# A change to a kernel

A Trainium2 kernel in raw Bass. Each change is traced through the code before it is run; then its result is given, and at the end why.

## The inputs

From the reference program:

~~~python
kernel_name = 'mk_metaformer_d1_conv_nchw256_r4_d8863b'
~~~

The reference program's inputs, by name, type and shape:

~~~text
x: float32 [16, 64, 56, 56]
L0_conv_weight: float32 [64, 64, 3, 3]
L0_conv_bias: float32 [64]
L0_ffn_W_gat: float32 [64, 16]
L0_ffn_att_src: float32 [4, 4]
L0_ffn_att_dst: float32 [4, 4]
L0_ffn_b_gat: float32 [16]
L0_ffn_ln_gamma: float32 [16]
L0_ffn_ln_beta: float32 [16]
L0_ffn_W1: float32 [4, 64, 128]
L0_ffn_b1: float32 [4, 128]
L0_ffn_W2: float32 [4, 128, 64]
L0_ffn_b2: float32 [4, 64]
L0_ffn_edge_index: int32 [2, 262144]
~~~

## The kernel

This version passes the check below. Parts that the changes do not touch are left out, as marked.

~~~python
from contextlib import ExitStack, contextmanager
import concourse.bass as bass
from concourse import mybir
F32 = mybir.dt.float32
BF16 = mybir.dt.bfloat16
I32 = mybir.dt.int32
U32 = mybir.dt.uint32
U16 = mybir.dt.uint16
ALU = mybir.AluOpType
ACT = mybir.ActivationFunctionType
AX = mybir.AxisListType
P = 128
B, CH, HGT, WID = 16, 64, 56, 56
HALF_ROWS = HGT // 2
HALF = HALF_ROWS * WID
CHUNKS = 4
CHUNK = HALF // CHUNKS
CHUNK_ROWS = HALF_ROWS // CHUNKS
TAPS = 9
M = B * HGT * WID
TOK = 112
TOK_TILES = HALF // TOK
# ... lines 23 to 34 left out
ECOLS = EDGES // P
HEADS, DIM = 4, 4
FEAT = HEADS * DIM
ROW = FEAT + 2 * HEADS
VALS = FEAT + HEADS
BLK = 1024
BLK_BITS, LO_BITS = 10, 7
HI = BLK // P
NB = M // BLK
NQ = M // P
SORT_TILES = 64
SG = ECOLS // SORT_TILES
STEP = 32
RUN = 4
RUN_BITS = 2
FIELDS = 4
RUN_COLS = -(-((P * SORT_TILES + NB * (RUN - 1)) // RUN) // P)
SLOT_COLS = RUN_COLS * RUN
U = 4
UNIT_RUN_BITS = 7
UG = 4
G = UG * U
# ... lines 57 to 79 left out
def hold(eng, sem, value, turns):
    eng.wait_ge(sem, value)
    eng.sem_inc(turns, 1)
@contextmanager
def rolled(eng, start, stop, sig, per_trip):
    first = sig.value
# ... lines 86 to 90 left out
def build(nc, x, conv_w, conv_b, w_gat, att_src, att_dst, b_gat, ln_g, ln_b, w1, b1, w2, b2, edges, out):
    ctx = ExitStack()
    with ctx:
        def sb(name, shape, dt=F32):
            return ctx.enter_context(nc.sbuf_tensor(name, shape, dt))
        def sems(names):
            return {n: ctx.enter_context(nc.semaphore(n)) for n in names.split()}
# ... lines 98 to 101 left out
        x1_d = dram("x1_d", [B * CHUNKS, P, CHUNK])
        t_d = dram("t_d", [B * CHUNKS, P, CHUNK])
# ... lines 104 to 116 left out
        eps_c = sb("eps_c", [P, 1])
        eps_t = sb("eps_t", [P, 1])
        scratch_i = sb("scratch_i", [P, P], I32)
        cbias = sb("cbias", [P, 1])
        proj = sb("proj", [P, 2, ROW])
# ... lines 122 to 130 left out
        A = ctx.enter_context(nc.psum_tensor("A", [P, 4, 512], F32))
        C = ctx.enter_context(nc.psum_tensor("C", [P, 4, 512], F32))
        with ExitStack() as ph:
            def tb(name, shape, dt=F32):
                return ph.enter_context(nc.sbuf_tensor(name, shape, dt))
# ... lines 136 to 138 left out
            cw_t = tb("cw_t", [P, TAPS, P], BF16)
            src = tb("src", [P, ECOLS], I32)
            dst = tb("dst", [P, ECOLS], I32)
            X, D = [], []
# ... lines 143 to 146 left out
            Q = [tb(f"Q{k}", [P, HALF_ROWS + 2, WID + 2], BF16) for k in range(2)]
            dev = tb("dev", [TOK, TOK_TILES, 2])
            rstd = tb("rstd", [TOK, TOK_TILES, 2])
            rows = tb("rows", [TOK, TOK_TILES, 2 * ROW])
# ... lines 151 to 156 left out
            rec = tb("rec", [P, ECOLS // STEP, FIELDS, STEP], BF16)
# ... lines 158 to 201 left out
            sent = [ctx.enter_context(nc.semaphore(f"sent{k}")) for k in range(2)]
# ... lines 203 to 212 left out
            def _(sp):
# ... lines 214 to 216 left out
                for h in range(2):
# ... lines 218 to 220 left out
                    sp.dma_start(proj[a:a + CH, h, 0:FEAT], w_gat).then_inc(s["weights_loaded"], 16)
                    sp.dma_start(w1s[a:a + CH], w1.rearrange("e d f -> d e f")).then_inc(s["weights_loaded"], 16)
                for k, v in enumerate((b_gat, ln_g, ln_b)):
                    sp.dma_start(vecs[:, k, :], v.rearrange("(k f) -> k f", k=1).broadcast_to([P, FEAT])).then_inc(s["weights_loaded"], 16)
                for k, v in enumerate((att_src, att_dst)):
                    sp.dma_start(att[:, k, :], v.rearrange("(k h) d -> k (h d)", k=1).broadcast_to([P, FEAT])).then_inc(s["weights_loaded"], 16)
# ... lines 227 to 232 left out
                def load_x(b, k):
                    for h in range(2):
                        sp.dma_start(X[k][h * CH:(h + 1) * CH].rearrange("p c n -> p (c n)"), pixels(x, b, h)).then_inc(s[f"x_loaded{k}"], 16)
                def store_normed(i, k, more):
                    hold(sp, s["normed"], i * 2 + k + 1, s["sp_turns"])
                    for h in range(2):
                        sp.dma_start(xn_img[i * 2 + k, h], D[k][h * CH:(h + 1) * CH].rearrange("p c n -> p (c n)")).then_inc(s[f"xn_stored{k}"], 16)
# ... lines 240 to 247 left out
                for k in range(2):
                    store_normed(B // 2 - 1, k, False)
                for k in range(2):
                    sp.wait_ge(s[f"xn_stored{k}"], B // 2 * 32)
# ... lines 252 to 254 left out
                def store_q(i, k, more):
                    hold(sp, s["quantised"], i * 2 + k + 1, s["sp_turns"])
                    sp.dma_start(xq_flat[:, i * 2 + k], Fq[k]).then_inc(s[f"q_stored{k}"], 16)
                    if more:
# ... lines 259 to 261 left out
                with sp.Fori(0, QCHUNKS // 2 - 1) as i:
# ... lines 263 to 266 left out
                for k in range(2):
                    sp.wait_ge(s[f"q_stored{k}"], (QCHUNKS + 1 - k) // 2 * 16)
                def load_c(b, k):
                    for h in range(2):
                        r = 0 if h == 0 else HALF_ROWS - 1
# ... lines 272 to 296 stand in the diff
                sp.wait_ge(s["rows_stored"], B * 32)
                sp.wait_ge(s["blk_stored"], 16)
            @block.gpsimd
            def _(pool):
                step = Signal(s["pstep"])
# ... lines 302 to 316 left out
                link(pool, pool.memset(eps_c[:], 1e-6), step)
                link(pool, pool.memset(eps_t[:], 1e-5), step)
# ... lines 319 to 337 left out
                n = TILES * FIELDS // 8
# ... lines 339 to 341 left out
                with pool.Fori(0, SG // 2) as i:
                    for k in range(2):
                        hold(pool, s["group_slots"], i * 2 + k + 1, s["pool_turns"])
                        hold(pool, s["group_out"], i * 2 + k + 1, s["pool_turns"])
                        for c in range(RUN_COLS):
                            pool.indirect_dma_start(edge_d, bass.IndirectOffsetOnAxis(ap=slots[:, k, c:c + 1], axis=0),
                                                    run_slots[:, k, c * RUN:(c + 1) * RUN, :].rearrange("p c v -> p (c v)"), None).then_inc(sent[k], 16)
                for k in range(2):
                    pool.wait_ge(sent[k], SG // 2 * RUN_COLS * 16)
            def mean_of(pe, src_t, done):
# ... lines 352 to 361 stand in the diff
                for j in range(TOK_TILES):
                    for h in range(2):
                        mm = pe.matmul(A[h * CH:(h + 1) * CH, j // 4, (j % 4) * TOK:(j % 4 + 1) * TOK],
                                       rstd[:, j, h:h + 1].broadcast_to([TOK, CH]), ident[0:TOK, 0:TOK], start=True, stop=True)
                mm.then_inc(done, 1)
            @block.tensor
            def _(pe):
                pe.wait_ge(s["const_ready"], 1)
                pe.wait_ge(s["counted"], 1)
                n = NB * SG // 4
                for k in range(4):
                    pe.matmul(A[:, k, 0:n], below[:], flat_count[:, k * n:(k + 1) * n], start=True, stop=True)
                    mm = pe.matmul(C[:, k, 0:n], ones[:], flat_count[:, k * n:(k + 1) * n], start=True, stop=True)
                mm.then_inc(s["prefix_ready"], 1)
                pe.wait_ge(s["w_blocks"], 1)
                for t in range(TAPS):
                    mm = pe.transpose(C[:].bitcast(BF16)[:, t // 4, (t % 4) * P:(t % 4 + 1) * P], cw_bd[:, t, :], ident_h[:])
                mm.then_inc(s["w_turned"], 1)
                pe.wait_ge(s["w_ready"], 1)
                def sort_step(g, k, j):
                    if j == 0 and not (isinstance(g, int) and g < 2):
                        pe.wait_ge(s["group_out"], g - 1)
                    pe.wait_ge(s["spread_steps"], g * 2 + j + 1)
                    fields = wide_rec[:, j].rearrange("p v c t -> p (v c) t")
                    for t in range(STEP):
                        mm = pe.matmul(C[:, k, 0:FIELDS * SLOT_COLS], hot_lo[:, j, :, t], fields[:, :, t],
                                       start=(j == 0 and t == 0), stop=(j == 1 and t == STEP - 1))
                    mm.then_inc(s["step_sums"], 1)
                def norm_pair(i):
                    for k in range(2):
                        b = i * 2 + k
                        if not (isinstance(b, int) and b == 0):
                            pe.wait_ge(s["normed"], b)
                        pe.wait_ge(s[f"x_loaded{k}"], i * 32 + 32)
                        mean_of(pe, X[k], s["mean_ready"])
                        pe.wait_ge(s["squared"], b + 1)
                        variance_of(pe, s["var_ready"])
                        pe.wait_ge(s["rstd_ready"], b + 1)
                        spread_rstd(pe, s["rstd_spread"])
                norm_pair(0)
                with pe.Fori(1, B // 2) as i:
                    norm_pair(i)
                for k in range(2):
                    for j in range(2):
                        sort_step(k, k, j)
                with pe.Fori(1, SG // 4) as i:
# ... lines 408 to 437 stand in the diff
                act.wait_ge(s["blocks_ready"], 1)
                act.dma_start(blk_d.rearrange("(p k) -> p k", p=P), unit_blk_i[:]).then_inc(s["blk_stored"], 16)
                def group_out(i, k):
                    act.wait_ge(s["step_sums"], i * 4 + k * 2 + 2)
                    if not (isinstance(i, int) and i == 0):
                        act.wait_ge(sent[k], i * (RUN_COLS * 16))
# ... lines 444 to 450 stand in the diff
                        act.activation(S[:], D[k], ACT.Square).then_inc(s["squared"], 1)
                        act.wait_ge(s["var_ready"], i * 2 + k + 1)
                        deviations(eps_c, s["deviated"])
                for k in range(2):
                    group_out(0, k)
# ... lines 456 to 476 stand in the diff
                def L(instr):
                    link(dve, instr, step)
                dve.wait_ge(s["edges_loaded"], 32)
                field_i = run[:].bitcast(I32)
                L(dve.tensor_scalar(field_i, dst[:], BLK_BITS, None, ALU.arith_shift_right))
                L(dve.tensor_copy(blk_h[:], field_i))
                for b in range(NB):
                    L(dve.tensor_scalar(mask_h[:], blk_h[:], float(b), None, ALU.is_equal))
                    L(dve.tensor_reduce(count[:, b, :], mask_h[:].rearrange("p (g t) -> p g t", g=SG), AX.X, ALU.add))
                dve.engine_nop().then_inc(s["counted"], 1)
                by_step = field_i.rearrange("p (n t) -> p n t", t=STEP)
                L(dve.tensor_scalar(field_i, src[:], 8, None, ALU.arith_shift_right))
                L(dve.tensor_copy(rec[:, :, 0, :], by_step))
                L(dve.tensor_scalar(field_i, src[:], 255, None, ALU.bitwise_and))
                L(dve.tensor_copy(rec[:, :, 1, :], by_step))
                L(dve.tensor_scalar(field_i, dst[:], P - 1, None, ALU.bitwise_and))
                L(dve.tensor_copy(rec[:, :, 2, :], by_step))
                L(dve.tensor_scalar(field_i, dst[:], LO_BITS, HI - 1, ALU.arith_shift_right, ALU.bitwise_and))
                L(dve.tensor_scalar(rec[:, :, 3, :], by_step, 1.0, None, ALU.add))
# ... lines 496 to 520 left out
                L(dve.tensor_tensor(shift_g[:, :, 0:NB].rearrange("p g b -> p b g"), before,
                                    start_b[:].rearrange("p (b k) -> p b k", k=1).broadcast_to([P, NB, SG]), ALU.add))
                L(dve.tensor_scalar(shift_g[:, :, NB], lane[:, 0:SG], float(P * RUN_COLS), float(P * PLACES), ALU.mult, ALU.add))
                L(dve.tensor_copy(runs_g[:, :, 0:NB], runs.rearrange("p b g -> p g b")))
                L(dve.memset(runs_g[:, :, NB:BLKS], 0.0))
                L(dve.tensor_tensor_scan(local[:].rearrange("p g b -> p (g b)"), keep[:].rearrange("p g b -> p (g b)"),
                                         runs_g.rearrange("p g b -> p (g b)"), 0.0, ALU.mult, ALU.add))
# ... lines 528 to 531 left out
                L(dve.tensor_scalar(before, local[:, :, 0:NB].rearrange("p g b -> p b g"), float(RUN), -1.0, ALU.mult, ALU.add))
                L(dve.tensor_tensor(banks(flat_before), banks(flat_before), A[:, :, 0:n], ALU.add))
                L(dve.tensor_copy(jump[:, :, 0:1], before[:, :, 0:1]))
                L(dve.tensor_tensor(jump[:, :, 1:SG], before[:, :, 1:SG], before[:, :, 0:SG - 1], ALU.subtract))
                L(dve.tensor_tensor(jump[:, :, 1:SG], jump[:, :, 1:SG], count[:, :, 0:SG - 1], ALU.subtract))
                L(dve.memset(pos[:], 0.0))
                def rank(b):
                    L(dve.tensor_scalar(mask_h[:], blk_h[:], lane[:, bass.ds(b, 1)], None, ALU.is_equal))
                    L(dve.tensor_copy(inj[:].rearrange("p (g t) -> p g t", g=SG)[:, :, 0], jump[:, bass.ds(b, 1), :].rearrange("p k g -> p (k g)")))
# ... lines 541 to 547 stand in the diff
                    cols = bass.ds((g * 2 + j) * STEP, STEP)
                    def over(v, n):
# ... lines 550 to 557 stand in the diff
                    L(dve.tensor_tensor(reached[:], local[:, here, :].broadcast_to([P, RUN_COLS, BLKS]),
                                        run_no[:].rearrange("p (c k) -> p c k", k=1).broadcast_to([P, RUN_COLS, BLKS]), ALU.is_le))
                    L(dve.tensor_tensor(reached[:], reached[:], delta[:, here, :].broadcast_to([P, RUN_COLS, BLKS]), ALU.mult))
                    L(dve.tensor_reduce(place[:], reached[:], AX.X, ALU.add))
                    L(dve.tensor_tensor(place_i[:], place[:], run_no[:], ALU.add))
                    L(dve.tensor_scalar(place_p[:], place_i[:], P - 1, None, ALU.bitwise_and))
                    L(dve.tensor_scalar(place_i[:], place_i[:], LO_BITS, None, ALU.arith_shift_right))
                    if not (isinstance(i, int) and i == 0):
                        dve.wait_ge(sent[k], i * (RUN_COLS * 16))
                    dve.scalar_tensor_tensor(out=slots[:, k, :].bitcast(I32), in0=place_p[:], scalar=float(ALL_PLACES), in1=place_i[:],
                                             op0=ALU.mult, op1=ALU.add).then_inc(s["group_slots"], 1)
                SORT_LINKS = 2 * 2 + 6
                def quantise(vals, whole, quant, n):
                    def wide(v):
                        return v.rearrange("p (n k) -> p n k", k=1).broadcast_to([P, n, GROUP])
                    L(dve.tensor_reduce(gmax[:, 0:n], vals, AX.X, ALU.max, apply_absolute_value=True))
                    L(dve.tensor_scalar(gmax[:, 0:n], gmax[:, 0:n], TINY, None, ALU.max))
                    L(dve.tensor_scalar(gscale[:, 0:n].bitcast(I32), gmax[:, 0:n].bitcast(I32), EXP_BITS, None, ALU.bitwise_and))
                    L(dve.tensor_scalar(ginv[:, 0:n].bitcast(I32), gscale[:, 0:n].bitcast(I32), -1.0, float(INV_BITS), ALU.mult, ALU.add))
                    L(dve.tensor_scalar(ginv[:, 0:n], ginv[:, 0:n], 128.0, None, ALU.mult))
                    L(dve.tensor_scalar(gscale[:, 0:n], gscale[:, 0:n], 1.0 / 128.0, None, ALU.mult))
                    L(dve.tensor_tensor(vals, vals, wide(ginv[:, 0:n]), ALU.mult))
# ... lines 580 to 600 left out
                dve.tensor_copy(cw_t[:, 8], C[:].bitcast(BF16)[:, 2, 0:P]).then_inc(s["w_ready"], 1)
                per_image = NB // B
                def scale(t, done):
# ... lines 604 to 606 left out
                    dve.tensor_tensor(flat[:, split:HALF], flat[:, split:HALF], A[:, 3, 0:HALF - split], ALU.mult).then_inc(done, 1)
                def norm_pair(i):
                    for k in range(2):
# ... lines 610 to 613 left out
                        dve.tensor_tensor(D[k], X[k], A[:, :, 0:CHUNK], ALU.subtract).then_inc(s["centred"], 1)
                        rank(b * per_image)
                        dve.wait_ge(s["deviated"], b + 1)
                        dve.reciprocal(rstd[:], dev[:]).then_inc(s["rstd_ready"], 1)
                        rank(b * per_image + 1)
                        dve.wait_ge(s["rstd_spread"], b + 1)
                        scale(D[k], s["normed"])
# ... lines 621 to 623 left out
                with rolled(dve, 1, B // 2, step, 2 * (1 + per_image * 4)) as i:
                    norm_pair(i)
                for r in range(B * per_image, NB):
# ... lines 627 to 633 left out
                L(dve.scalar_tensor_tensor(out=slot_col, in0=rest_i, scalar=float(RUN), in1=slot_i, op0=ALU.mult, op1=ALU.add))
                def quantise_chunk(i, k):
                    dve.wait_ge(s[f"f_loaded{k}"], i * 16 + 16)
                    if not (isinstance(i, int) and i == 0):
                        dve.wait_ge(s[f"q_stored{k}"], i * 16)
                    quantise(F[k], Fq[k], Fq[k], QGROUPS).then_inc(s["quantised"], 1)
                def quantise_and_sort(i):
# ... lines 641 to 646 stand in the diff
                with rolled(dve, 1, SG // 4, step, 2 * (9 + SORT_LINKS)) as i:
                    quantise_and_sort(i)
                quantise_chunk(QCHUNKS // 2, 0)
# ... lines 650 to 667 stand in the diff
                with rolled(dve, 1, B // 2, step, 2 * (1 + SORT_LINKS)) as i:
                    image_pair(i)
        with ExitStack() as ph:
            def tb(name, shape, dt=F32):
                return ph.enter_context(nc.sbuf_tensor(name, shape, dt))
            nodes = tb("nodes", [P, NQ, ROW])
            acc = tb("acc", [P, NQ, VALS])
            srt = tb("srt", [P, TILES, FIELDS], BF16)
# ... lines 676 to 687 left out
            gath = tb("gath", [P, BUFS, G, ROW])
# ... lines 689 to 699 left out
            mlp = tb("mlp", [P, 2, 2, CHUNK])
# ... lines 701 to 707 left out
            mlp_stored = [ctx.enter_context(nc.semaphore(f"mlp_stored{h}")) for h in range(2)]
            gathered = [ctx.enter_context(nc.semaphore(f"gathered{k}")) for k in range(BUFS)]
            gate_stored = [ctx.enter_context(nc.semaphore(f"gate_stored{k}")) for k in range(4)]
# ... lines 711 to 725 left out
            def _(sp):
                sp.dma_start(srt[:].rearrange("p c k -> p (c k)"), edge_d.rearrange("(p n) e -> p (n e)", p=P)[:, 0:TILES * FIELDS]).then_inc(s["sorted_loaded"], 16)
                sp.dma_start(blk_row[:], blk_d.rearrange("(k n) -> k n", k=1)).then_inc(s["sorted_loaded"], 16)
                for k in range(4):
                    n = NQ // 4
                    sp.dma_start(nodes[:, k * n:(k + 1) * n, :], node_d.rearrange("(q l) f -> l q f", l=P)[:, k * n:(k + 1) * n, :]).then_inc(s["nodes_loaded"], 16)
                for h in range(2):
                    sp.dma_start(T[h * CH:(h + 1) * CH], t_d[0, h * CH:(h + 1) * CH]).then_inc(s[f"t_loaded{h}"], 16)
                with sp.Fori(1, MLP_CHUNKS) as m:
                    for h in range(2):
                        hold(sp, s[f"t_used{h}"], m, s["sp_turns2"])
                        sp.dma_start(T[h * CH:(h + 1) * CH], t_d[m, h * CH:(h + 1) * CH]).then_inc(s[f"t_loaded{h}"], 16)
                for k in range(NQ // GQ):
                    sp.wait_ge(s["gates_copied"], k + 1)
                    sp.dma_start(gate_d[k].rearrange("q e l -> (q e) l"), gate_rows[:, k % 4, :]).then_inc(gate_stored[k % 4], 16)
                for k in range(4):
                    sp.wait_ge(gate_stored[k], 16 * len(range(k, NQ // GQ, 4)))
            @block.gpsimd
# ... lines 744 to 750 stand in the diff
                    link(pool, pool.tensor_copy(places[:, k, :].bitcast(I32), src_no[:, bass.ds((i * BUFS + k) * G, G)]), step)
                    pool.sem_inc(s["pool_turns2"], 1)
                    for j in range(G):
                        pool.indirect_dma_start(gath[:, k, j, :], None, node_d,
                                                bass.IndirectOffsetOnAxis(ap=places[:, k, j:j + 1], axis=0)).then_inc(gathered[k], 16)
# ... lines 756 to 761 left out
            def _(act):
                act.wait_ge(s["self_logits"], 1)
                act.activation(nb[:], nb[:], ACT.Exp).then_inc(s["self_weights"], 1)
                def turned_copy(g, half):
                    act.wait_ge(s["turned"], g * 2 + half + 1)
                    if not (isinstance(g, int) and g == 0):
                        act.wait_ge(s["picked_ready"], g * 2 - 1 + half)
                    for c in range(2):
                        t = half * G // 2 + c * 4
                        act.copy(lo_hot_t[:, t:t + 4, :].rearrange("p t e -> p (t e)"), A[:, c, :]).then_inc(s["turned_copied"], 1)
# ... lines 772 to 774 left out
                def gelu(m, h, e):
                    v = (m * 2 + h) * EXPERTS + e
                    act.wait_ge(s["hidden"], v + 1)
                    act.activation(hid[:], A[:, 2, 0:CHUNK], ACT.Gelu, bias=b1s[:, e:e + 1]).then_inc(s["gelu_ready"], 1)
                def pair_out(m, h, j):
# ... lines 780 to 782 left out
                    act.activation(mlp[:, h, j, :], A[:, 3, 0:CHUNK], ACT.Identity, bias=b2s[:, j:j + 1]).then_inc(s["pair_out"], 1)
                    if j == 1:
                        act.wait_ge(s["pair_out"], (m * 2 + h) * 2 + 2)
                        act.sem_inc(s["act_turns2"], 1)
                        act.dma_start(mlp_d[m, h].rearrange("p j n -> p (j n)"), mlp[:, h].rearrange("p j n -> p (j n)")).then_inc(mlp_stored[h], 16)
                def stage_dst(g, k):
# ... lines 789 to 792 left out
                    for v in range(UG):
                        act.copy(dst_rows[:, k % 2, v], nodes[:, bass.ds(qs[v], HI), FEAT + HEADS:ROW]).then_inc(s["dst_rows_ready"], 1)
# ... lines 795 to 817 left out
                act.wait_ge(s["nodes_loaded"], 64)
# ... lines 819 to 840 left out
                act.activation(na[:, :, 1], na[:, :, 0], ACT.Sqrt, bias=eps_t[:], scale=1.0 / FEAT).then_inc(s["sqrt_ready"], 1)
# ... lines 842 to 844 left out
            def _(pe):
                pe.wait_ge(s["amax_rows"], 1)
                pe.transpose(C[0:HEADS, 1, 0:P], amax[:], ident[:]).then_inc(s["amax_turned"], 1)
                pe.wait_ge(s["amax_diag"], 1)
                pe.matmul(A[:, 3, 0:HEADS], ones[0:HEADS, :], amax_d[:], start=True, stop=True).then_inc(s["amax_spread"], 1)
                def turn(g, k, half):
# ... lines 851 to 854 left out
                    for j in range(G // 2):
                        mm = pe.transpose(A[:, j // 4, (j % 4) * P:(j % 4 + 1) * P], lo_hot[:, k, half * G // 2 + j, :], ident[:])
                    mm.then_inc(s["turned"], 1)
                def pick_dst(g, k, half):
# ... lines 859 to 862 left out
                    for t in range(half * G // 2, (half + 1) * G // 2):
                        mm = pe.matmul(C[:, 0, t * HI * HEADS:(t + 1) * HI * HEADS], lo_hot_t[:, t, :],
                                       dst_rows[:, k % 2, t // U].rearrange("p h f -> p (h f)"), start=True, stop=True)
                    mm.then_inc(s["picked_ready"], 1)
                def scatter(g, k, units):
                    if units[0] == 0:
                        pe.wait_ge(s["spread_ready"], g + 1)
                    for u in units:
                        bank, at = bank_of(u)
                        for j in range(U):
                            mm = pe.matmul(C[:, bank, at:at + HI * VALS], lo_hot[:, k, u * U + j, :],
                                           spread[:, u * U + j].rearrange("p h v -> p (h v)"), start=(j == 0), stop=(j == U - 1))
                        if u % 2:
                            mm.then_inc(s["scattered"], 1)
                def up(m, h, e):
# ... lines 878 to 880 left out
                    pe.matmul(A[:, 2, 0:CHUNK], w1s[a, e, :], T[a, :], start=True, stop=True).then_inc(s["hidden"], 1)
# ... lines 882 to 884 left out
                def down(m, h, e):
# ... lines 886 to 890 left out
                    mm = pe.matmul(A[a, 3, 0:CHUNK], w2s[:, e, :], hid[:], start=True, stop=True)
                    if e % 2:
                        mm.then_inc(s["pair_done"], 1)
# ... lines 894 to 918 left out
                pe.wait_ge(s["nodes_loaded"], 64)
# ... lines 920 to 933 left out
                for k in range(NQ // GQ):
# ... lines 935 to 938 left out
                    pe.transpose(A[0:GQ * 3 * EXPERTS, k % 4, 0:P // 2].bitcast(BF16), parts[:, k * GQ:(k + 1) * GQ, :].rearrange("p q e -> p (q e)"), ident_h[:]).then_inc(s["gates_turned"], 1)
            @block.vector
            def _(dve):
# ... lines 942 to 945 left out
                dve.scalar_tensor_tensor(out=src_no[:], in0=srt[:, :, 0], scalar=256.0, in1=srt[:, :, 1], op0=ALU.mult, op1=ALU.add).then_inc(s["src_ready"], 1)
                dve.wait_ge(s["nodes_loaded"], 64)
                a_src, a_dst = nodes[:, :, FEAT:FEAT + HEADS], nodes[:, :, FEAT + HEADS:ROW]
                dve.tensor_reduce(amax[:], a_src.rearrange("p q f -> p f q"), AX.X, ALU.max).then_inc(s["amax_rows"], 1)
                dve.wait_ge(s["amax_turned"], 1)
                L(dve.tensor_reduce(amax_t[:], C[0:HEADS, 1, 0:P], AX.X, ALU.max))
                dve.tensor_scalar(amax_d[:], ident[0:HEADS, 0:HEADS], amax_t[:], None, ALU.mult).then_inc(s["amax_diag"], 1)
# ... lines 953 to 974 left out
                def logits(g, i, k):
                    dve.wait_ge(s["picked_ready"], g * 2 + 2)
                    dve.tensor_tensor(picked[:], C[:, 0, 0:G * HI * HEADS].rearrange("p (t h f) -> p t f h", t=G, h=HI),
                                      hi_hot[:, k].rearrange("p t (k h) -> p t k h", k=1).broadcast_to([P, G, HEADS, HI]),
                                      ALU.mult).then_inc(s["picked_read"], 1)
# ... lines 980 to 995 left out
                def spread_out(g, k):
# ... lines 997 to 999 left out
                    dve.tensor_tensor(h4, gath[:, k % BUFS, :, 0:FEAT].rearrange("p t (h d) -> p t h d", h=HEADS),
                                      weight[:].rearrange("p t (h k) -> p t h k", k=1).broadcast_to([P, G, HEADS, DIM]),
                                      ALU.mult).then_inc(s["rows_used"], 1)
                    dve.wait_ge(s["rows_used"], g + 1)
                    dve.tensor_tensor(spread[:], hi_hot[:, k].rearrange("p t (h k) -> p t h k", k=1).broadcast_to([P, G, HI, VALS]),
                                      vals[:].rearrange("p t (k v) -> p t k v", k=1).broadcast_to([P, G, HI, VALS]),
                                      ALU.mult).then_inc(s["spread_ready"], 1)
# ... lines 1007 to 1026 left out
                dev = nodes[:, :, 0:FEAT]
# ... lines 1028 to 1033 left out
                dve.tensor_tensor(dev, dev, na[:, :, 1:2].broadcast_to([P, NQ, FEAT]), ALU.subtract).then_inc(s["squares_ready"], 1)
                dve.wait_ge(s["sqvar_ready"], 1)
                dve.tensor_reduce(na[:, :, 0], agg, AX.X, ALU.add).then_inc(s["squares_ready"], 1)
# ... lines 1037 to 1053 left out
                L(dve.tensor_reduce(top, na[:], AX.X, ALU.max))
                dve.tensor_tensor(nb[:], na[:], acc[:, :, EXPERTS:EXPERTS + 1].broadcast_to([P, NQ, EXPERTS]), ALU.subtract).then_inc(s["exp_in"], 1)
                dve.wait_ge(s["exp_ready"], 1)
                L(dve.tensor_scalar(rank, rank, 1.5, None, ALU.is_lt))
                L(dve.tensor_tensor(nb[:], nb[:], rank, ALU.mult))
                L(dve.tensor_reduce(total, nb[:], AX.X, ALU.add))
                L(dve.reciprocal(top, total))
                L(dve.tensor_tensor(nb[:], nb[:], acc[:, :, EXPERTS:EXPERTS + 1].broadcast_to([P, NQ, EXPERTS]), ALU.mult))
# ... lines 1062 to 1068 left out
                for k in range(NQ // GQ):
                    dve.wait_ge(s["gates_turned"], k + 1)
                    if k >= 4:
                        dve.wait_ge(gate_stored[k % 4], 16 * (k // 4))
                    dve.tensor_copy(gate_rows[:, k % 4, :], A[0:GQ * 3 * EXPERTS, k % 4, 0:P // 2].bitcast(BF16)).then_inc(s["gates_copied"], 1)
        with ExitStack() as ph:
# ... lines 1075 to 1086 stand in the diff
            STEPS = 2 * PER
            out_rows = out.rearrange("b c (s k r) w -> b k s c (r w)", s=2, k=CHUNKS)
            @block.sync
            def _(sp):
                def load(n, k):
                    sp.dma_start(mlp[:, k], mlp_d[n].rearrange("s p j n -> p s j n")).then_inc(chunk_in[k], 16)
                    sp.dma_start(X1[:, k], x1_d[n]).then_inc(chunk_in[k], 16)
# ... lines 1094 to 1119 stand in the diff
                    w = (t * 2 + h) * 2 + j
                    n = (t % PER) // CHUNKS * HGT * WID + h * HALF + t % CHUNKS * CHUNK
                    if j == 0 and h == 0 and t % PER == 0:
                        pe.wait_ge(s[f"gate_loaded{t // PER}"], r * 16 + 16)
                    if w >= 4 or not first:
                        pe.wait_ge(s["gated_ready"], r * STEPS * 4 + w - 3)
                    pe.matmul(A[:, w % 4, 0:CHUNK], pick[:, 2 * j:2 * j + 2, :].rearrange("e k c -> e (k c)"),
                              gate_t[:, t // PER].rearrange("e q l -> e (q l)")[:, n:n + CHUNK], start=True, stop=True).then_inc(s["gate_ready"], 1)
                def fold_pair(r, t, h, j, first):
                    w = (t * 2 + h) * 2 + j
                    if h == 0 and j == 0 and (t >= 2 or not first):
                        pe.wait_ge(s["summed3"], r * STEPS + t - 1)
                    pe.wait_ge(s["gated_ready"], r * STEPS * 4 + w + 1)
                    pe.matmul(C[h * CH:(h + 1) * CH, t % 2, 0:CHUNK], fold[:], gated[:, w % 4, :],
                              start=(j == 0), stop=(j == 1)).then_inc(s["folded"], 1)
                def round_of(r, first):
                    todo = [(t, h, j) for t in range(STEPS) for h in range(2) for j in range(2)]
                    for w, at in enumerate(todo):
                        spread_gates(r, *at, first)
                        if w >= 2:
                            fold_pair(r, *todo[w - 2], first)
                    for at in todo[-2:]:
                        fold_pair(r, *at, first)
                round_of(0, True)
                with pe.Fori(1, ROUNDS) as r:
                    round_of(r, False)
            @block.vector
# ... lines 1147 to 1163 stand in the diff
                round_of(0, True)
                with dve.Fori(1, ROUNDS) as r:
                    round_of(r, False)
_INS = ['x', 'L0_conv_weight', 'L0_conv_bias', 'L0_ffn_W_gat', 'L0_ffn_att_src', 'L0_ffn_att_dst', 'L0_ffn_b_gat',
        'L0_ffn_ln_gamma', 'L0_ffn_ln_beta', 'L0_ffn_W1', 'L0_ffn_b1', 'L0_ffn_W2', 'L0_ffn_b2', 'L0_ffn_edge_index']
def kernel(**inputs):
# ... lines 1170 to 1178 left out
    args.append(nc.dram_tensor("out_0", (B, CH, HGT, WID), F32, kind="ExternalOutput").ap())
# ... lines 1180 to 1182 left out
~~~

## The check

Each version is built for the chip and then run in the instruction-level simulator with its race detector on. The run must end, and the outputs must be finite and agree with the reference within bounds. A version can fail by a data race, a semaphore race, a deadlock, NaN or inf, wrong values, a read of memory that it has not written, or a refusal by the build. The simulator fills memory that was never written with NaN and refuses most reads of bytes that still belong to an earlier tile.

## Change 1, to the kernel above

~~~diff
--- before.py
+++ after.py
@@ -272,25 +272,29 @@
                         sp.dma_start(Q[k][h * CH:(h + 1) * CH, 1 - h:1 - h + HALF_ROWS + 1, 1:WID + 1],
                                      xq_img[b, :, r:r + HALF_ROWS + 1, :]).then_inc(s[f"c_loaded{k}"], 16)
                         sp.dma_start(X[k][h * CH:(h + 1) * CH].rearrange("p c n -> p (c n)"), pixels(x, b, h)).then_inc(s[f"c_loaded{k}"], 16)
-                def store_c(i, k, more):
-                    b = i * 2 + k
-                    hold(sp, s["summed"], b + 1, s["sp_turns"])
-                    sp.dma_start(x1_d[bass.ds(b * CHUNKS, CHUNKS)].rearrange("c p n -> p c n"), X[k]).then_inc(s[f"x1_stored{k}"], 16)
-                    hold(sp, s["tokens_ready"], b + 1, s["sp_turns"])
-                    sp.dma_start(t_d[bass.ds(b * CHUNKS, CHUNKS)].rearrange("c p n -> p c n"), D[k]).then_inc(s[f"t_stored{k}"], 16)
-                    if more:
-                        hold(sp, s[f"x1_stored{k}"], i * 16 + 16, s["sp_turns"])
-                        load_c(b + 2, k)
+                def store_rows(b):
                     hold(sp, s["rows_ready"], b + 1, s["sp_turns"])
                     for h in range(2):
                         sp.dma_start(node_img[b, h], rows[:, :, h * ROW:(h + 1) * ROW]).then_inc(s["rows_stored"], 16)
+                def store_pair(i, more):
+                    for k in range(2):
+                        b = i * 2 + k
+                        hold(sp, s["summed"], b + 1, s["sp_turns"])
+                        sp.dma_start(x1_d[bass.ds(b * CHUNKS, CHUNKS)].rearrange("c p n -> p c n"), X[k]).then_inc(s[f"x1_stored{k}"], 16)
+                        if not (isinstance(b, int) and b == 0):
+                            store_rows(b - 1)
+                        hold(sp, s["tokens_ready"], b + 1, s["sp_turns"])
+                        sp.dma_start(t_d[bass.ds(b * CHUNKS, CHUNKS)].rearrange("c p n -> p c n"), D[k]).then_inc(s[f"t_stored{k}"], 16)
+                        if more:
+                            hold(sp, s[f"x1_stored{k}"], i * 16 + 16, s["sp_turns"])
+                            load_c(b + 2, k)
                 for k in range(2):
                     load_c(k, k)
-                with sp.Fori(0, B // 2 - 1) as i:
-                    for k in range(2):
-                        store_c(i, k, True)
-                for k in range(2):
-                    store_c(B // 2 - 1, k, False)
+                store_pair(0, True)
+                with sp.Fori(1, B // 2 - 1) as i:
+                    store_pair(i, True)
+                store_pair(B // 2 - 1, False)
+                store_rows(B - 1)
                 for k in range(2):
                     sp.wait_ge(s[f"x1_stored{k}"], B // 2 * 16)
                     sp.wait_ge(s[f"t_stored{k}"], B // 2 * 16)
@@ -352,10 +356,11 @@
                 for c in range(CHUNKS):
                     mm = pe.matmul(A[:, c, 0:CHUNK], halves[:], src_t[:, c, :], start=True, stop=True)
                 mm.then_inc(done, 1)
+            VAR_AT = 512 - 2 * TOK_TILES
             def variance_of(pe, done):
                 squares = S[:].rearrange("p c n -> p (c n)")
                 for j in range(TOK_TILES):
-                    mm = pe.matmul(C[0:TOK, 2, j * 2:(j + 1) * 2], squares[:, j * TOK:(j + 1) * TOK],
+                    mm = pe.matmul(C[0:TOK, 3, VAR_AT + j * 2:VAR_AT + (j + 1) * 2], squares[:, j * TOK:(j + 1) * TOK],
                                    halves[:].rearrange("p (h c) -> p h c", h=2)[:, :, 0], start=True, stop=True)
                 mm.then_inc(done, 1)
             def spread_rstd(pe, done):
@@ -408,30 +413,44 @@
                     for k in range(2):
                         for j in range(2):
                             sort_step(i * 2 + k, k, j)
-                with pe.Fori(0, B // 2) as i:
+                def convolve(i, k):
+                    pe.wait_ge(s[f"c_loaded{k}"], i * 64 + 64)
+                    for c in range(CHUNKS):
+                        for t in range(TAPS):
+                            r0 = c * CHUNK_ROWS + t // 3
+                            mm = pe.matmul(A[:, c, 0:CHUNK], cw_t[:, t, :], Q[k][:, r0:r0 + CHUNK_ROWS, t % 3:t % 3 + WID],
+                                           start=(t == 0), stop=(t == TAPS - 1))
+                    mm.then_inc(s["conv_done"], 1)
+                def project(b, k):
+                    if not (isinstance(b, int) and b == 0):
+                        pe.wait_ge(s["rows_ready"], b)
+                    tokens = D[k].rearrange("p c n -> p (c n)")
+                    for j in range(TOK_TILES):
+                        mm = pe.matmul(C[0:TOK, 2 + j // 7, (j % 7) * 2 * ROW:(j % 7 + 1) * 2 * ROW],
+                                       tokens[:, j * TOK:(j + 1) * TOK], proj[:].rearrange("p s f -> p (s f)"), start=True, stop=True)
+                    mm.then_inc(s["projected"], 1)
+                def image_pair(i, last=False):
                     for k in range(2):
                         b, g = i * 2 + k, i * 2 + k + SG // 2
-                        pe.wait_ge(s[f"c_loaded{k}"], i * 64 + 64)
-                        for c in range(CHUNKS):
-                            for t in range(TAPS):
-                                r0 = c * CHUNK_ROWS + t // 3
-                                mm = pe.matmul(A[:, c, 0:CHUNK], cw_t[:, t, :], Q[k][:, r0:r0 + CHUNK_ROWS, t % 3:t % 3 + WID],
-                                               start=(t == 0), stop=(t == TAPS - 1))
-                        mm.then_inc(s["conv_done"], 1)
                         pe.wait_ge(s["summed"], b + 1)
                         mean_of(pe, X[k], s["mean2_ready"])
-                        sort_step(g, k, 0)
+                        if not (isinstance(b, int) and b == 0):
+                            project(b - 1, 1 - k)
                         pe.wait_ge(s["squared2"], b + 1)
                         variance_of(pe, s["var2_ready"])
+                        sort_step(g, k, 0)
                         pe.wait_ge(s["rstd2_ready"], b + 1)
                         spread_rstd(pe, s["rstd2_spread"])
+                        pe.wait_ge(s["tokens_ready"], b + 1)
+                        if not (last and k == 1):
+                            convolve(i + k, 1 - k)
                         sort_step(g, k, 1)
-                        pe.wait_ge(s["tokens_ready"], b + 1)
-                        tokens = D[k].rearrange("p c n -> p (c n)")
-                        for j in range(TOK_TILES):
-                            mm = pe.matmul(C[0:TOK, 2 + j // 7, (j % 7) * 2 * ROW:(j % 7 + 1) * 2 * ROW],
-                                           tokens[:, j * TOK:(j + 1) * TOK], proj[:].rearrange("p s f -> p (s f)"), start=True, stop=True)
-                        mm.then_inc(s["projected"], 1)
+                convolve(0, 0)
+                image_pair(0)
+                with pe.Fori(1, B // 2 - 1) as i:
+                    image_pair(i)
+                image_pair(B // 2 - 1, True)
+                project(B - 1, 1)
             @block.scalar
             def _(act):
                 act.wait_ge(s["const_ready"], 1)
@@ -444,7 +463,7 @@
                     act.copy(run_slots[:, k].rearrange("p c v -> p v c"),
                              C[:, k, 0:FIELDS * SLOT_COLS].rearrange("p (v c) -> p v c", v=FIELDS)).then_inc(s["group_out"], 1)
                 def deviations(eps, ready):
-                    act.activation(dev[:].rearrange("p j h -> p (j h)"), C[0:TOK, 2, 0:2 * TOK_TILES], ACT.Sqrt, bias=eps[0:TOK]).then_inc(ready, 1)
+                    act.activation(dev[:].rearrange("p j h -> p (j h)"), C[0:TOK, 3, VAR_AT:VAR_AT + 2 * TOK_TILES], ACT.Sqrt, bias=eps[0:TOK]).then_inc(ready, 1)
                 with act.Fori(0, B // 2) as i:
                     for k in range(2):
                         act.wait_ge(s["centred"], i * 2 + k + 1)
@@ -456,21 +475,25 @@
                 with act.Fori(1, SG // 4) as i:
                     for k in range(2):
                         group_out(i, k)
+                def rows_out(b):
+                    act.wait_ge(s["projected"], b + 1)
+                    if not (isinstance(b, int) and b == 0):
+                        act.wait_ge(s["rows_stored"], b * 32)
+                    act.copy(rows[:].rearrange("p (k j) f -> p k (j f)", k=2), C[0:TOK, 2:4, 0:14 * ROW]).then_inc(s["rows_ready"], 1)
                 def image_pair(i):
                     for k in range(2):
                         b = i * 2 + k
                         act.wait_ge(s["centred2"], b + 1)
                         act.activation(S[:], D[k], ACT.Square).then_inc(s["squared2"], 1)
+                        if not (isinstance(b, int) and b == 0):
+                            rows_out(b - 1)
                         act.wait_ge(s["var2_ready"], b + 1)
                         deviations(eps_t, s["deviated2"])
                         group_out(i + SG // 4, k)
-                        act.wait_ge(s["projected"], b + 1)
-                        if not (isinstance(b, int) and b == 0):
-                            act.wait_ge(s["rows_stored"], b * 32)
-                        act.copy(rows[:].rearrange("p (k j) f -> p k (j f)", k=2), C[0:TOK, 2:4, 0:14 * ROW]).then_inc(s["rows_ready"], 1)
                 image_pair(0)
                 with act.Fori(1, B // 2) as i:
                     image_pair(i)
+                rows_out(B - 1)
             @block.vector
             def _(dve):
                 step = Signal(s["vstep"])
@@ -541,7 +564,7 @@
                     L(dve.tensor_tensor_scan(run[:], mask_h[:], inj[:], 0.0, ALU.add, ALU.add))
                     dve.sem_inc(s["dve_turns"], 1)
                     L(dve.copy_predicated(pos[:], mask_h[:].bitcast(U16), run[:]))
-                def spread_step(i, k, j):
+                def one_hot_step(i, k, j):
                     g = i * 2 + k
                     if not (isinstance(g, int) and g == 0):
                         dve.wait_ge(s["step_sums"], g * 2 + j - 1)
@@ -550,8 +573,9 @@
                         return v.rearrange("p (k t) -> p k t", k=1).broadcast_to([P, n, STEP])
                     L(dve.tensor_tensor(hot_lo[:, j], lane_h[:], over(slot_lo[:, cols], P), ALU.is_equal))
                     L(dve.tensor_tensor(hot_col, lane_h[:, 0:SLOT_COLS, :], over(slot_col[:, cols], SLOT_COLS), ALU.is_equal))
+                def spread_step(i, k, j):
                     dve.tensor_tensor(wide_rec[:, j], hot_col.rearrange("p (k c) t -> p k c t", k=1).broadcast_to([P, FIELDS, SLOT_COLS, STEP]),
-                                      rec[:, bass.ds(g * 2 + j, 1), :, :].rearrange("p k v t -> p v k t").broadcast_to([P, FIELDS, SLOT_COLS, STEP]),
+                                      rec[:, bass.ds(i * 4 + k * 2 + j, 1), :, :].rearrange("p k v t -> p v k t").broadcast_to([P, FIELDS, SLOT_COLS, STEP]),
                                       ALU.mult).then_inc(s["spread_steps"], 1)
                 def group_places(i, k):
                     here = bass.ds(i * 2 + k, 1)
@@ -641,6 +665,7 @@
                     for k in range(2):
                         quantise_chunk(i, k)
                         for j in range(2):
+                            one_hot_step(i, k, j)
                             spread_step(i, k, j)
                         group_places(i, k)
                 quantise_and_sort(0)
@@ -650,18 +675,20 @@
                 def image_pair(i):
                     for k in range(2):
                         b = i * 2 + k
-                        spread_step(i + SG // 4, k, 0)
+                        one_hot_step(i + SG // 4, k, 0)
                         dve.wait_ge(s["conv_done"], b + 1)
                         dve.scalar_tensor_tensor(out=X[k], in0=A[:, :, 0:CHUNK], scalar=cbias[:], in1=X[k],
                                                  op0=ALU.add, op1=ALU.add).then_inc(s["summed"], 1)
-                        group_places(i + SG // 4, k)
+                        spread_step(i + SG // 4, k, 0)
                         dve.wait_ge(s["mean2_ready"], b + 1)
                         if not (isinstance(i, int) and i == 0):
                             dve.wait_ge(s[f"t_stored{k}"], i * 16)
                         dve.tensor_tensor(D[k], X[k], A[:, :, 0:CHUNK], ALU.subtract).then_inc(s["centred2"], 1)
-                        spread_step(i + SG // 4, k, 1)
+                        group_places(i + SG // 4, k)
                         dve.wait_ge(s["deviated2"], b + 1)
                         dve.reciprocal(rstd[:], dev[:]).then_inc(s["rstd2_ready"], 1)
+                        one_hot_step(i + SG // 4, k, 1)
+                        spread_step(i + SG // 4, k, 1)
                         dve.wait_ge(s["rstd2_spread"], b + 1)
                         scale(D[k], s["tokens_ready"])
                 image_pair(0)
@@ -744,7 +771,6 @@
             def _(pool):
                 step = Signal(s["places_ready"])
                 pool.wait_ge(s["src_ready"], 1)
-                pool.wait_ge(s["nodes_loaded"], 64)
                 def gather(i, k):
                     if not (isinstance(i, int) and i == 0):
                         pool.wait_ge(s["rows_used"], (i - 1) * BUFS + k + 1)
@@ -1075,12 +1101,13 @@
             def tb(name, shape, dt=F32):
                 return ph.enter_context(nc.sbuf_tensor(name, shape, dt))
             gate_t = tb("gate_t", [3 * EXPERTS, 2, PAIR_Q, P], BF16)
-            mlp = tb("mlp3", [P, 4, 2, 2, CHUNK])
-            X1 = tb("X1", [P, 4, CHUNK])
+            NBUF, AHEAD = 8, 6
+            mlp = tb("mlp3", [P, NBUF, 2, 2, CHUNK])
+            X1 = tb("X1", [P, NBUF, CHUNK])
             gated = tb("gated", [P, 4, CHUNK])
             s = sems("gate_ready gated_ready folded summed3 sp_turns3 gate_loaded0 gate_loaded1")
-            chunk_in = [ctx.enter_context(nc.semaphore(f"chunk_in{k}")) for k in range(4)]
-            chunk_out = [ctx.enter_context(nc.semaphore(f"chunk_out{k}")) for k in range(4)]
+            chunk_in = [ctx.enter_context(nc.semaphore(f"chunk_in{k}")) for k in range(NBUF)]
+            chunk_out = [ctx.enter_context(nc.semaphore(f"chunk_out{k}")) for k in range(NBUF)]
             block = ph.enter_context(nc.Block())
             ROUNDS = B // 4
             PER = 2 * CHUNKS
@@ -1094,26 +1121,29 @@
                 def load_gates(pair, half):
                     sp.dma_start(gate_t[:, half], gate_d.rearrange("k q e l -> e (k q) l")[:, bass.ds(pair * PAIR_Q, PAIR_Q), :]).then_inc(s[f"gate_loaded{half}"], 16)
                 load_gates(0, 0)
-                for k in range(4):
+                for k in range(AHEAD):
                     load(k, k)
                 load_gates(1, 1)
-                def store_and_load(r, t, more):
-                    k = t % 4
+                def store_and_load(r, t, more, first=False):
+                    k, ahead = t % NBUF, (t + AHEAD) % NBUF
                     hold(sp, s["summed3"], r * STEPS + t + 1, s["sp_turns3"])
                     for h in range(2):
                         sp.dma_start(out_rows[r * 4 + t // CHUNKS, t % CHUNKS, h], X1[h * CH:(h + 1) * CH, k]).then_inc(chunk_out[k], 16)
-                    if more or t < STEPS - 4:
-                        hold(sp, chunk_out[k], (r * 4 + t // 4 + 1) * 32, s["sp_turns3"])
-                        load(r * STEPS + t + 4, k)
+                    if more or t < STEPS - AHEAD:
+                        if not first or t >= NBUF - AHEAD:
+                            hold(sp, chunk_out[ahead], (r * (STEPS // NBUF) + (t + AHEAD) // NBUF) * 32, s["sp_turns3"])
+                        load(r * STEPS + t + AHEAD, ahead)
                     if more and t % PER == PER - 1:
                         load_gates(r * 2 + 2 + t // PER, t // PER)
-                with sp.Fori(0, ROUNDS - 1) as r:
+                for t in range(STEPS):
+                    store_and_load(0, t, True, True)
+                with sp.Fori(1, ROUNDS - 1) as r:
                     for t in range(STEPS):
                         store_and_load(r, t, True)
                 for t in range(STEPS):
                     store_and_load(ROUNDS - 1, t, False)
-                for k in range(4):
-                    sp.wait_ge(chunk_out[k], ROUNDS * STEPS // 4 * 32)
+                for k in range(NBUF):
+                    sp.wait_ge(chunk_out[k], ROUNDS * STEPS // NBUF * 32)
             @block.tensor
             def _(pe):
                 def spread_gates(r, t, h, j, first):
@@ -1147,17 +1177,17 @@
             def _(dve):
                 def add_x1(r, t):
                     dve.wait_ge(s["folded"], (r * STEPS + t + 1) * 4)
-                    dve.tensor_tensor(X1[:, t % 4], X1[:, t % 4], C[:, t % 2, 0:CHUNK], ALU.add).then_inc(s["summed3"], 1)
+                    dve.tensor_tensor(X1[:, t % NBUF], X1[:, t % NBUF], C[:, t % 2, 0:CHUNK], ALU.add).then_inc(s["summed3"], 1)
                 def round_of(r, first):
                     for t in range(STEPS):
-                        dve.wait_ge(chunk_in[t % 4], (r * 4 + t // 4 + 1) * 32)
+                        dve.wait_ge(chunk_in[t % NBUF], (r * (STEPS // NBUF) + t // NBUF + 1) * 32)
                         for h in range(2):
                             for j in range(2):
                                 w = (t * 2 + h) * 2 + j
                                 dve.wait_ge(s["gate_ready"], r * STEPS * 4 + w + 1)
                                 if w >= 4 or not first:
                                     dve.wait_ge(s["folded"], r * STEPS * 4 + w - 3)
-                                dve.tensor_tensor(gated[:, w % 4, :], mlp[:, t % 4, h, j, :], A[:, w % 4, 0:CHUNK], ALU.mult).then_inc(s["gated_ready"], 1)
+                                dve.tensor_tensor(gated[:, w % 4, :], mlp[:, t % NBUF, h, j, :], A[:, w % 4, 0:CHUNK], ALU.mult).then_inc(s["gated_ready"], 1)
                         if t:
                             add_x1(r, t - 1)
                     add_x1(r, STEPS - 1)
~~~

### Trace

1. Hunks in order.
 - SP: `store_c` becomes `store_rows` and `store_pair`. It touches X, D, rows, x1_d, t_d, node_img and their semaphores; the rows store runs one image late.
 - PE: `variance_of` moves from C bank 2, columns 0:28, to C bank 3 at `VAR_AT`.
 - PE: the image loop is split into `convolve`, `project` and `image_pair`. It touches A, C banks 0-3, Q, X, D and S.
 - ACT: `deviations` reads the new place; `rows_out` runs one image late.
 - DVE: `spread_step` is split into `one_hot_step` and `spread_step`, and `group_places` moves.
 - Phase 2 Pool: the wait on nodes_loaded goes.
 - Phase 3: 8 buffers and 6 loads ahead, touching mlp3, X1, chunk_in and chunk_out.

2. Sizes. HALF = 28*56 = 1568, TOK_TILES = 14, CHUNK = 392. FEAT = 16 and HEADS = 4, so ROW = 24. VAR_AT = 512 - 28 = 484, and the variance occupies columns 484:512 of bank 3. The projection writes 7*48 = 336 columns, 0:336, of banks 2 and 3. The bytes are disjoint, and each matmul stays in one bank.

3. SP order: can `store_rows(b - 1)` before the tokens_ready hold deadlock? At b = 1 it needs rows_ready >= 1. ACT gives that in image 1 after centred2 >= 2 and projected >= 1. PE runs `project(0, 1)`... corrected: at k = 1 the call is `project(b - 1, 1 - k)`, so D[0] holds image 0, which is right. That follows `mean_of` for image 1, needing only summed >= 2. centred2 for image 1 needs mean2_ready >= 2, and t_stored only for i > 0. None of these waits on SP's later work, so no cycle. At b = 2, t_stored0 >= 16 comes from SP's image 0. The tail `store_rows(15)` matches `rows_out(B - 1)` and `project(B - 1, 1)`; rows_stored totals 16*32 = `B * 32`.

4. Convolution ahead: does A get overwritten early? `pe.wait_ge(s["tokens_ready"], b + 1)` precedes `convolve(i + k, 1 - k)`, and tokens_ready follows `scale`, the last reader of A. k = 0 convolves image 2i+1 with c_loaded1 >= i*64+64; k = 1 convolves image 2(i+1) with c_loaded0 >= (i+1)*64+64. `load_c` makes four increments of 16, so counts agree. Image 15 is followed by none because of `last and k == 1`. Q[k] is reloaded only behind summed b + 1, which follows conv_done. Closed.

5. D[k] held longer: `project(b)` now runs in image b + 1, and DVE rewrites D[k] in image b + 2. DVE waits mean2_ready >= b + 3; PE issues that mean after `project(b)`. The Trainium skill (TensorE page) states that matmuls start and complete in program order, so the read is finished. Closed by that wait.

6. Sorting. hot_lo[j] and wide_rec[j] are guarded by `dve.wait_ge(s["step_sums"], g * 2 + j - 1)` in `one_hot_step`, always before the matching `spread_step`. Between one-hot and spread for j = 0 only the summed addition runs, into X[k]. PE's `sort_step(g, k, 0)` finds spread_steps raised before DVE waits on mean2_ready. For j = 1 DVE spreads before waiting on rstd2_spread, and PE sorts after tokens_ready. Links per image stay 2+2+6+1, so `2 * (1 + SORT_LINKS)` holds. `i * 4 + k * 2 + j` equals the old g*2+j.

7. C bank 3 in the image loop: what separates ACT's late row copy from PE's variance? For image b >= 1 PE runs `project(b - 1, 1 - k)`, then `pe.wait_ge(s["squared2"], b + 1)`, then `variance_of(pe, s["var2_ready"])`, writing C[0:112, 3, 484:512]. ACT runs `act.activation(S[:], D[k], ACT.Square).then_inc(s["squared2"], 1)`, then `rows_out(b - 1)`: wait projected >= b, then copy from `C[0:TOK, 2:4, 0:14 * ROW]`.
 Take b = 1. ACT raises squared2 to 2 before the copy starts. PE needs only squared2 >= 2 and its own projection. It does not wait for rows_ready >= 1; that wait sits at the head of `project(1)`, in image 2. If the square ends last, squared2 = 2 lets PE begin the variance as ACT begins the copy. If the projection ends last, projected = 1 lets ACT begin as PE falls through. Both schedules put PE writes and an ACT read on bank 3, partitions 0:112, with no order between them.

8. Do disjoint columns close it? No byte is shared: 0:336 against 484:512. The Trainium skill (PSUM page) says a TensorE write and a ScalarE read on one bank and quadrant at once raise a collision even at disjoint columns, and that the guard must be by bank and quadrant. All four quadrants coincide here. The check counts a bank conflict as a race. In the old order the variance used bank 2, `deviations` ended before the projection through deviated2 and tokens_ready, and ACT's row copy was followed on PE by nothing into bank 2 until much later: the next variance needed squared2 of the next image, which ACT issued after the copy. So the overlap is new.

9. The other end: `deviations` reads bank 3 after var2_ready >= b + 1. The next PE writer of bank 3 is `project(b)` in image b + 1, after summed b + 2, which DVE raises after deviated2 b + 1. Ordered. In the first norm phase bank 3 is used by the variance alone among the printed lines.

10. Phase 2 Pool: `src_ready` still guards src_no, and the gathers read node_d in DRAM, whose stores are waited for by `rows_stored, B * 32`. The nodes SBUF tile is not read by Pool. Closed.

11. Phase 3. STEPS = 16, ROUNDS = 4. In round 0, t = 0 and 1 load fresh buffers 6 and 7 without a hold; t = 2 loads chunk 8 into buffer 0 behind chunk_out[0] >= 32, the store of chunk 0. In round 1, t = 0 loads chunk 22 into buffer 6 behind (2+0)*32 = 64, chunks 6 and 14. The last round loads up to t = 9, chunk 63. DVE waits chunk_in at (2r + t//8 + 1)*32, matching two loads per use. The final total 4*16/8*32 = 256 is eight stores of 32. The buffers take 50176 + 12544 bytes per partition, far below the limit.

12. The remaining places close. The one fault is step 7: PE's variance and ACT's row copy share bank 3 unordered from image 1 on. It precedes the output, and values need not differ in a byte-exact simulation, so a wrong-value result ranks below it. The doubt left is whether the detector judges by bank or by bytes; the check names bank conflicts, so a race is the forecast.

Verdict before the run: it fails with a data race (chance of passing: 30 in 100).

### Result

The version failed with a data race.

~~~text
PsumBankConflict: PSUM bank conflict (core 0): PE WRITE(C) and the earlier Activation READ(C) both use PSUM bank 7, partitions 0-31, and nothing orders them: the earlier instruction is Activation instruction #54 and engine PE is only synchronized with Activation instructions through #53.
Prior Instruction I-2236 : ACT TensorCopy wait:S[projected]>=1 out=[dt.float32@rows_set:[[672, 112], [1, 672]]] in=[dt.float32@C_set+1024:[[2048, 112], [512, 2], [1, 336]]]  update:S[rows_ready]++1
Current Instruction I-1330 :  PE Matmult wait:S[squared2]>=2 out=[dt.float32@C_set+2020:[[2048, 112], [1, 2]]] in=[dt.float32@halves_set:[[128, 128], [64, 2]], dt.float32@S_set:[[1568, 128], [1, 112]]] start_tensor_calc=True stop_tensor_calc=True tile_size=(128, 128) tile_position=(0, 0) 
~~~

## Trying a fix

Step 7 found it: PsumBankConflict pairs ACT's row copy, `wait:S[projected]>=1`, reading `C_set+1024`, with PE's variance matmul, `wait:S[squared2]>=2`, writing `C_set+2020`, which is bank 3, column 484. PE needs `rows_ready >= b` before `variance_of`; `projected` and `squared2` cannot supply it.

~~~diff
--- before.py
+++ after.py
@@ -437,4 +437,5 @@
                         if not (isinstance(b, int) and b == 0):
                             project(b - 1, 1 - k)
+                            pe.wait_ge(s["rows_ready"], b)
                         pe.wait_ge(s["squared2"], b + 1)
                         variance_of(pe, s["var2_ready"])
~~~

The copy in `rows_out(b - 1)` raises `rows_ready` to b, so the variance starts after its bank is read. No cycle appears: that copy needs `projected >= b`, already issued, and the rows store of image b - 2, which SP reaches without this variance. The next `rows_ready` increment needs the following projection, so the wait is free of a semaphore race. The remaining risk is a later fault, perhaps in the rebuilt buffers of phase 3. Chance of passing: 86 in 100.

The patched version passed the check.

The run confirms that `rows_ready >= b` ahead of `variance_of` orders the variance after the row copy, and no further fault showed in the check; the patched version was not run on a chip. The patch cures the fault: the variance, and with it the `sort_step(g, k, 0)` that follows it on PE, now starts after that copy. The `rows_ready` wait at the head of `project` is now redundant and could go.

## Why change 1 failed

The rule comes from the message and the Trainium skill's PSUM page: bank and quadrant decide, not bytes. Before the change ACT issued the next Square after the row copy, so the `squared2` wait covered that copy for the next variance.

A run on a chip would be harmed if the two coincide: the PSUM page reports PSUM_COLLISION and wrong reads even at disjoint columns (not run here).

The trace in hindsight. The forecast was right, by the right cause. Steps 7 and 8 decided it, and the message names the same pair and the same bank. Step 12 is false where it says that "the check names bank conflicts": the check as printed lists a data race and names no bank. The result settles the closing doubt about "whether the detector judges by bank or by bytes": it reported the bank although the columns are disjoint. Step 9's reason does not hold for image 15: the tail's `project(B - 1, 1)` runs in no later image and follows no `summed` of one. There PE's wait for `tokens_ready >= 16`, which DVE raises after its `deviated2` wait, gives the order. Step 10 leans on left-out lines for how `rows_stored`, waited for by SP, orders the next block's Pool gathers. The patched version keeps that removal of the `nodes_loaded` wait, as well as the later row stores and the eight buffers.

To carry over. When a PSUM evacuation is deferred past the signal that releases the next matmul, check that every later PE write to the same bank and quadrants comes after a wait on the evacuation or on something ordered after it. Disjoint columns do not protect it.
